# A change to a kernel

A Trainium2 kernel in raw Bass. Each change is traced through the code before it is run; then its result is given, and at the end why.

## The inputs

From the reference program:

~~~python
kernel_name = 'mk_gnn_ffn_d1_gnn_r64_5c7ece'
~~~

The reference program's inputs, by name, type and shape:

~~~text
x: float32 [20000, 256]
src: int32 [10000]
dst: int32 [10000]
edge_attr_3: float32 [10000, 3]
edge_attr_8: float32 [10000, 8]
L0_gnn_fc_w1: float32 [8, 64]
L0_gnn_fc_w2: float32 [64, 320]
L0_gnn_lin_w0: float32 [64, 64]
L0_gnn_lin_w1: float32 [64, 64]
L0_ffn_gate_w: float32 [256, 8]
L0_ffn_gate_b: float32 [8]
L0_ffn_w1: float32 [8, 256, 1024]
L0_ffn_b1: float32 [8, 1024]
L0_ffn_w2: float32 [8, 1024, 256]
L0_ffn_b2: float32 [8, 256]
~~~

## The kernel

This version passes the check below. Parts that the changes do not touch are left out, as marked.

~~~python
from contextlib import ExitStack
import numpy as np
import concourse.bass as bass
from concourse import mybir
ALU = mybir.AluOpType
ACT = mybir.ActivationFunctionType
AX = mybir.AxisListType
F32 = mybir.dt.float32
F32R = mybir.dt.float32r
BF16 = mybir.dt.bfloat16
I32 = mybir.dt.int32
U32 = mybir.dt.uint32
P = 128
D = 256
MUL = 64
NN, NE = 20000, 10000
GT = 4
GR = GT * P
NG = -(-NN // GR)
NT = NG * GT
ROWS = NG * GR
EG = -(-NE // GR)
EPAD = EG * GR
NEXP, HID = 8, 1024
# ... lines 25 to 35 stand in the diff
    def __init__(self, engine, sem, spare=None):
        self.engine, self.sem, self.base, self.n, self.spare = engine, sem, 0, 0, spare
    def apart(self):
        self.engine.sem_inc(self.spare, 1)
    def mark(self, ins):
        ins.then_inc(self.sem, 1)
        self.n += 1
        return ins
    def wait(self, back=0):
        self.engine.wait_ge(self.sem, self.base + (self.n - back))
    def link(self, ins):
        self.mark(ins)
        self.wait()
        if self.spare is not None:
            self.apart()
    def enter(self, base):
        self.base, self.n = base, 0
class Constants:
    def __init__(self, ctx, nc, io):
        self.io = io
        self.tiles = {}
        for name, shape in (
            ("ident", [P, P]),
            ("gate_w", [P, 2, NEXP]),
            ("gate_b", [P, NEXP]),
            ("valid", [P, NT]),
# ... lines 62 to 68 stand in the diff
            ("b1", [P, NEXP, HID // P]),
        ):
            self.tiles[name] = ctx.enter_context(nc.sbuf_tensor(f"c_{name}", shape, F32))
        self.loaded = ctx.enter_context(nc.semaphore("constants_loaded"))
    def load(self, sp):
        for name, tile in self.tiles.items():
            sp.dma_start(tile[:], self.io[name]).then_inc(self.loaded, 16)
    def wait(self, engine):
        engine.wait_ge(self.loaded, 16 * len(self.tiles))
    def __getitem__(self, name):
        return self.tiles[name]
def edge_and_node_block(nc, io, x1, constants):
# ... lines 81 to 84 left out
    SLOTS = 14
# ... lines 86 to 89 left out
    with ExitStack() as ctx:
        def sb(name, shape, dt=F32):
            return ctx.enter_context(nc.sbuf_tensor(name, shape, dt))
        def ps(name, shape, dt=F32):
            return ctx.enter_context(nc.psum_tensor(name, shape, dt))
        def sem(name):
            return ctx.enter_context(nc.semaphore(name))
        src = sb("src", [P, EG * GT], I32)
        dst_col = sb("dst_col", [P, EG * GT], I32)
# ... lines 99 to 153 left out
        ps_h = ps("ps_h", [MUL, GR])
# ... lines 155 to 178 left out
        y_ready = sem("y_ready")
# ... lines 180 to 195 left out
        def _(sp):
# ... lines 197 to 202 left out
            def load_embedding(g):
                sp.dma_start(emb[g % 2][:], io["emb"][g]).then_inc(emb_in[g % 2], 16)
            def load_receivers(g):
                sp.dma_start(dst_row[g % 2][:], dst_v[g:g + 1].broadcast_to([P, GR])).then_inc(dst_in[g % 2], 16)
# ... lines 207 to 214 left out
            sp.dma_start(src[:], io["src_tiles"]).then_inc(edges_in, 16)
            sp.dma_start(edge_vec[:], io["vec_tiles"]).then_inc(edges_in, 16)
            load_chunk(0)
            sp.dma_start(dst_col[:], io["dst_tiles"]).then_inc(tables_in, 16)
# ... lines 219 to 241 left out
            constants.wait(sp)
# ... lines 243 to 323 left out
        def _(act):
            def rows_by_direction(g, tiles):
# ... lines 326 to 329 left out
                if GT - 1 in tiles:
                    ins.then_inc(y_ready, 1)
            def normalised_rows(g):
# ... lines 333 to 335 left out
                for t in range(GT):
                    ins = nc.scalar.activation(y[g % 2][:, t, 0, :], rows[g][:, t, :], ACT.Identity,
                                               bias=edge_shift[g % 4][:, t:t + 1],
                                               scale=edge_rstd[g % 4][:, t:t + 1])
                ins.then_inc(y_first, 1)
            def radial_hidden(g):
# ... lines 342 to 344 left out
                nc.scalar.activation(hidden[:], ps_h[:], ACT.Silu, scale=8 ** -0.5).then_inc(hidden_ready, 1)
# ... lines 346 to 349 left out
            def add_own_rows(c):
# ... lines 351 to 356 left out
                for t in range(CT):
                    m = slice(first + t, first + t + 1)
                    ins = nc.scalar.activation(xin[h][:, t], xin[h][:, t], ACT.Identity,
                                               bias=node_bias[n % 4][:, m], scale=node_scale[n % 4][:, m])
# ... lines 361 to 378 left out
            for tile, name in ((fc1, "fc1"), (fc2, "fc2"), (trash, "trash"), (lin, "lin"), (upper, "upper")):
                act.dma_start(tile[:], io[name]).then_inc(tables_in, 16)
# ... lines 381 to 413 left out
        def _(pe):
            def radial_first(g):
# ... lines 416 to 418 left out
                nc.tensor.matmul(ps_h[:], fc1[:], emb[g % 2][:], start=True, stop=True).then_inc(ps_h_ready, 1)
# ... lines 420 to 459 left out
        def _(v):
            chain = Chain(v, dve_step)
            tt, ts = nc.vector.tensor_tensor, nc.vector.tensor_scalar
# ... lines 463 to 506 left out
            def receivers(g):
# ... lines 508 to 511 left out
                for t in range(GT):
                    ins = nc.vector.scalar_tensor_tensor(
# ... lines 514 to 521 left out
                tt(upd_row[:, GT * g:GT * (g + 1)], pick[:], trash[:], ALU.add).then_inc(row_ready, 1)
            def messages(g, between=None):
                h = g % 2
                v.wait_ge(y_ready, g + 1)
# ... lines 526 to 538 left out
                chain.wait(3)
# ... lines 540 to 546 left out
                chain.wait(3)
                chain.mark(tt(tmp_d[:], tmp_f[:], w(3), ALU.mult))
                chain.mark(tt(tmp_g[:], tmp_b[:], tmp_c[:], ALU.add))
                chain.wait(2)
                chain.mark(tt(vec(tmp_h), vec(tmp_a), w3(4), ALU.mult))
                chain.wait(2)
                chain.mark(tt(msg[h][:, :, :MUL], tmp_e[:], tmp_d[:], ALU.add))
                chain.wait(1)
                tt(msg[h][:, :, MUL:].rearrange("p t (i u) -> p t u i", i=3), vec(tmp_g), vec(tmp_h),
                   ALU.add).then_inc(msg_ready, 1)
            def step(g):
                receivers(g)
                if g + 1 < STEPS:
                    node_coefs(BATCH[4 * g + 2])
                    node_statistics(4 * g + 4)
                    messages(g, 4 * g + 5)
                    edge_statistics(g + 3)
                    node_coefs(BATCH[4 * g + 4])
                    edge_coefs(g + 2)
                    node_statistics(4 * g + 6)
                    node_statistics(4 * g + 7)
                else:
                    if g + 1 == STEPS:
                        node_coefs(BATCH[NC - 1])
                    messages(g)
                    edge_statistics(g + 3)
                    edge_coefs(g + 2)
            def directions():
                stt = nc.vector.scalar_tensor_tensor
                chain.link(ts(root_bits[:], edge_len[:].bitcast(I32), 1, None, ALU.logical_shift_right))
                chain.link(ts(root[:].bitcast(I32), root_bits[:], -1.0, float(MAGIC), ALU.mult, ALU.add))
                for _ in range(4):
                    chain.link(stt(out=root_t[:], in0=root[:], scalar=-0.5, in1=edge_len[:], op0=ALU.mult, op1=ALU.mult))
                    chain.link(tt(root_u[:], root_t[:], root[:], ALU.mult))
                    chain.link(stt(out=root[:], in0=root_u[:], scalar=1.5, in1=root[:], op0=ALU.add, op1=ALU.mult))
                chain.link(tt(root_t[:], edge_len[:], root[:], ALU.mult))
                chain.link(ts(root_u[:], root_t[:], 1e-9, None, ALU.add))
                chain.link(nc.vector.reciprocal(root_t[:], root_u[:]))
                tt(edge_dir[:], edge_vec[:], root_t[:].unsqueeze(2).broadcast_to([P, EG * GT, 3]),
                   ALU.mult).then_inc(dir_ready, 1)
            v.wait_ge(edges_in, 32)
            chain.link(tt(edge_sq[:], edge_vec[:], edge_vec[:], ALU.mult))
            chain.link(nc.vector.tensor_reduce(edge_len[:], edge_sq[:], AX.X, ALU.add))
            chain.link(ts(edge_vec[:], edge_vec[:], 3 ** 0.5, None, ALU.mult))
            directions()
            v.wait_ge(tables_in, 96)
            for n, f in enumerate((2 ** -0.5, 3 ** -0.5, 3 ** -0.5, 6 ** -0.5, 6 ** -0.5)):
                ins = ts(fc2[:, n * MUL:(n + 1) * MUL], fc2[:, n * MUL:(n + 1) * MUL], f / 8, None, ALU.mult)
# ... lines 595 to 597 left out
            chain.link(nc.vector.tensor_copy(dst_f[:], dst_col[:]))
            chain.link(tt(dst_less_trash[:].rearrange("p (g t) -> p g t", t=GT),
                          dst_f[:].rearrange("p (g t) -> p g t", t=GT),
                          trash[:].unsqueeze(1).broadcast_to([P, EG, GT]), ALU.subtract))
            ts(lin[:], lin[:], 1 / (16 * 8), None, ALU.mult).then_inc(lin_scaled, 1)
            node_statistics(1)
            node_coefs(0)
            edge_coefs(0)
            edge_statistics(1)
            node_coefs(1)
            edge_coefs(1)
            node_statistics(2)
            node_statistics(3)
# ... lines 611 to 617 stand in the diff
    KT = NT // V
    CG = 2
    NCO = NG // CG
    CC = CG * GT
    with ExitStack() as ctx:
        def sb(name, shape, dt=F32):
            return ctx.enter_context(nc.sbuf_tensor(name, shape, dt))
        def ps(name, shape, dt=F32):
            return ctx.enter_context(nc.psum_tensor(name, shape, dt))
        def sem(name):
            return ctx.enter_context(nc.semaphore(name))
# ... lines 629 to 637 left out
        put_trash = sb("put_trash", [P, BT + NST])
        row_bits = sb("row_bits", [P, NST + 2 * BT], I32)
        tile_bits = sb("tile_bits", [P, NST + 2 * BT], I32)
        ident = constants["ident"]
        gate_w = constants["gate_w"]
        gate_b = constants["gate_b"]
# ... lines 644 to 649 left out
        valid = constants["valid"]
        tile_no = constants["tile_no"]
        row_no = constants["row_no"]
        falling = constants["falling"]
        thresholds = constants["thresholds"]
        before_f = constants["before"]
        before = sb("before", [P, P], BF16)
        ones = sb("ones", [P, P], BF16)
        ones_row = constants["ones_row"]
        iota = constants["iota"]
# ... lines 660 to 665 left out
        first = sb("first", [P, NT], BF16)
        chosen = sb("chosen", [P, NT, NEXP], BF16)
        total = sb("total", [P, NEXP, NT])
        upto = sb("upto", [P, NEXP, NT])
        place = sb("place", [P, NT, NEXP])
        rank = sb("rank", [P, NT])
# ... lines 672 to 685 stand in the diff
        slot_tile = sb("slot_tile", [P, NT], BF16)
        slot_row = sb("slot_row", [P, NT], BF16)
        token_row = sb("token_row", [P, NST])
        token = sb("token", [P, NST])
        empty = sb("empty", [P, NST])
        with ExitStack() as of_load:
            def load_sb(name, shape, dt=F32):
                return of_load.enter_context(nc.sbuf_tensor(name, shape, dt))
            rows = load_sb("rows", [P, U, GT, D])
# ... lines 695 to 711 left out
        step_dve = sem("step_dve")
# ... lines 713 to 735 left out
        slots_ready = sem("slots_ready")
# ... lines 737 to 744 left out
        def _(sp):
# ... lines 746 to 749 left out
            sp.dma_start(put_trash[:], io["put_trash"]).then_inc(trash_in, 16)
# ... lines 751 to 760 left out
            sp.wait_ge(weights.b2_in, 16)
        @block.gpsimd
        def _(pool):
            chain = Chain(pool, step_pool)
            tt, ts = nc.gpsimd.tensor_tensor, nc.gpsimd.tensor_scalar
            def coefs(n):
# ... lines 767 to 770 left out
                chain.wait(1)
                chain.mark(tt(square[:], half_gap[:], half_gap[:], ALU.mult))
                chain.wait(1)
# ... lines 774 to 779 left out
                ts(stat[:, t, 1], centre[:], -1.0, None, ALU.mult).then_inc(coef_ready, 1)
# ... lines 781 to 827 left out
        def _(pe):
            def turn(g):
                pe.wait_ge(rows_in[g % U], 16 * (g // U + 1))
                if g >= 2:
                    pe.wait_ge(xt_dve, g - 1)
                for c in range(2):
                    for t in range(GT):
                        ins = nc.tensor.transpose(ps_t[g % 2][:, c, t * P:(t + 1) * P],
                                                  rows[:, g % U, t, c * P:(c + 1) * P], ident[:])
                ins.then_inc(turned, 1)
# ... lines 838 to 894 left out
        def _(v):
            chain = Chain(v, step_dve)
            tt, ts, stt, red = (nc.vector.tensor_tensor, nc.vector.tensor_scalar,
# ... lines 898 to 903 left out
            def turned_half(g):
# ... lines 905 to 907 left out
                tt(xt_lo[g % 2][:], ps_t[g % 2], xt_hi[g % 2][:].bitcast(F32), ALU.subtract).then_inc(xt_dve, 1)
            nc.vector.memset(mean_of[:], 1 / D).then_inc(mean_ready, 1)
# ... lines 910 to 915 left out
            chain.link(tt(centred[:], gate_w[:], ps_mean[:, :NEXP].unsqueeze(1).broadcast_to([P, 2, NEXP]),
                          ALU.subtract))
            chain.link(nc.vector.tensor_copy(gate_parts[:, :, 0], centred[:]))
            tt(gate_parts[:, :, 1], centred[:], gate_parts[:, :, 0].bitcast(F32), ALU.subtract).then_inc(gate_ready, 1)
# ... lines 920 to 924 left out
            def over_experts(x):
                return x.unsqueeze(2).broadcast_to([P, NT, NEXP])
            def over_tokens(x):
                return x[:].unsqueeze(1).broadcast_to([P, NT, NEXP])
            v.wait_ge(logits_taken, NG)
            chain.mark(tt(logits[:], raw_logits[:, :, :NEXP], raw_logits[:, :, NEXP:], ALU.add))
            v.wait_ge(coef_ready, NCO)
            chain.wait()
            chain.link(tt(below[:], logits[:], over_experts(stat[:, :, 0]), ALU.mult))
            chain.link(tt(logits[:], below[:], over_tokens(gate_b), ALU.add))
            chain.link(red(best[:], logits[:], AX.X, ALU.max))
            chain.link(tt(is_best[:], logits[:], over_experts(best[:]), ALU.is_equal))
            chain.link(tt(score[:], is_best[:], over_tokens(falling_b), ALU.mult))
            chain.link(red(first[:], score[:], AX.X, ALU.max))
            chain.mark(tt(chosen[:], score[:], over_experts(first[:]), ALU.is_equal))
            chain.wait()
            tt(chosen[:, NN // P:], chosen[:, NN // P:],
               valid[:, NN // P:].unsqueeze(2).broadcast_to([P, NT - NN // P, NEXP]),
               ALU.mult).then_inc(chosen_ready, 1)
            tt(below[:], logits[:], over_experts(best[:]), ALU.subtract).then_inc(below_ready, 1)
            v.wait_ge(total_ready, 1)
            for e in range(NEXP):
                ins = nc.vector.tensor_tensor_scan(upto[:, e], ones_row[:], total[:, e], 0.0, ALU.mult, ALU.add)
            chain.link(ins)
# ... lines 949 to 993 stand in the diff
                        .unsqueeze(2).broadcast_to([P, V // Q, n, Q]))
            def places(n):
                return iota_q[:, :n].unsqueeze(1).broadcast_to([P, V // Q, n, Q])
            for k in range(KT):
                h = k % 2
                if k >= 2:
                    v.wait_ge(table_step, k - 1)
                tt(in_row[h][:], places(P), by_slot(slot_row, k, P), ALU.is_equal).then_inc(in_row_ready, 1)
                tt(in_tile[h][:], places(NST), by_slot(slot_tile, k, NST), ALU.is_equal).then_inc(in_tile_ready, 1)
# ... lines 1003 to 1005 left out
                if k == 1:
                    v.wait_ge(power_ready, 1)
                    chain.link(red(power_sum[:], logits[:], AX.X, ALU.add))
                    nc.vector.reciprocal(stat[:, :, 2], power_sum[:]).then_inc(prob_kept, 1)
            v.wait_ge(table_step, KT)
            chain.link(nc.vector.tensor_copy(token_row[:], ps_row[:, :NST]))
            chain.link(stt(out=token[:], in0=ps_tile[:, :NST], scalar=float(P), in1=token_row[:], op0=ALU.mult,
                           op1=ALU.add))
            chain.mark(ts(empty[:], token[:], 0.0, float(ROWS), ALU.is_equal, ALU.mult))
            chain.mark(nc.vector.memset(idx_row[:], ROWS - 1))
            v.wait_ge(trash_in, 16)
            chain.mark(ts(put_row[:, :BT], put_trash[:, :BT], -1.0, None, ALU.add))
            chain.wait()
            chain.link(stt(out=idx_row[:, :NST, 0], in0=token[:], scalar=-1.0, in1=empty[:], op0=ALU.add, op1=ALU.add))
            chain.link(stt(out=empty[:], in0=token[:], scalar=0.0, in1=put_trash[:, BT:], op0=ALU.is_equal,
                           op1=ALU.mult))
            chain.mark(stt(out=put_row[:, BT:], in0=token[:], scalar=-1.0, in1=empty[:], op0=ALU.add, op1=ALU.add))
            chain.mark(ts(row_bits[:], idx_row[:, :, 0], P - 1, None, ALU.bitwise_and))
            chain.link(ts(tile_bits[:], idx_row[:, :, 0], 7, None, ALU.logical_shift_right))
            chain.link(stt(out=idx_row[:, :, 1], in0=row_bits[:], scalar=float(NT), in1=tile_bits[:], op0=ALU.mult,
                           op1=ALU.add))
class Weights:
    W1 = 2 * HID
    COLS = W1 + HID // P * D
    CUT = 512
    CUTS = COLS // CUT
    def __init__(self, ctx, nc, io):
        def sb(name, dt):
            return ctx.enter_context(nc.sbuf_tensor(name, [P, self.COLS], dt))
# ... lines 1035 to 1038 left out
        self.hi_ready = ctx.enter_context(nc.semaphore("hi_ready"))
        self.lo_ready = ctx.enter_context(nc.semaphore("lo_ready"))
        self.spare = ctx.enter_context(nc.semaphore("w_spare"))
        self.b2 = ctx.enter_context(nc.sbuf_tensor("b2", [P, NEXP, D], F32))
        self.b2_row = io["b2"]
        self.b2_in = ctx.enter_context(nc.semaphore("b2_in"))
        self.w1 = io["w1"].rearrange("e (k p) f -> e p k f", p=P)
        self.w2 = io["w2"].rearrange("e (f p) c -> e p f c", p=P)
    def load_b2(self, sp):
        sp.dma_start(self.b2[:].rearrange("p e c -> p (e c)"),
                     self.b2_row.broadcast_to([P, NEXP * D])).then_inc(self.b2_in, 16)
    def load(self, sp, e):
        sp.dma_start(self.raw[:, :self.W1].rearrange("p (k f) -> p k f", k=2),
                     self.w1[e]).then_inc(self.raw_in[0], 16)
        sp.dma_start(self.raw[:, self.W1:].rearrange("p (f c) -> p f c", c=D),
                     self.w2[e]).then_inc(self.raw_in[1], 16)
    def cut(self, n):
        return slice(n * self.CUT, (n + 1) * self.CUT)
    def split_high(self, nc, act, e, s, n):
        act.wait_ge(self.raw_in[n * self.CUT // self.W1], 16 * e + 16)
        nc.scalar.copy(self.hi[s][:, self.cut(n)], self.raw[:, self.cut(n)]).then_inc(self.hi_ready, 1)
    def split_low(self, engine, tensor_tensor, e, s, n):
        engine.wait_ge(self.raw_in[n * self.CUT // self.W1], 16 * e + 16)
        engine.wait_ge(self.hi_ready, self.CUTS * e + (n + 1))
# ... lines 1063 to 1069 stand in the diff
    W1 = weights.W1
    CUTS = weights.CUTS
    with ExitStack() as ctx:
        def sb(name, shape, dt=F32):
            return ctx.enter_context(nc.sbuf_tensor(name, shape, dt))
        def ps(name, shape, dt=F32):
            return ctx.enter_context(nc.psum_tensor(name, shape, dt))
        def sem(name):
            return ctx.enter_context(nc.semaphore(name))
        w_hi, w_lo = weights.hi, weights.lo
        hi_ready, lo_ready = weights.hi_ready, weights.lo_ready
        b1, b2, ident = constants["b1"], weights.b2, constants["ident"]
        idx_now = sb("idx_now", [P, BT, 2], I32)
        put_now = sb("put_now", [P, BT], I32)
        xg = sb("xg", [P, BT, D])
        sg = sb("sg", [P, BT, 4])
        xn = sb("f_xn", [P, BT, D])
        x_hi = sb("x_hi", [P, 2, BR], F32R)
        x_lo = sb("x_lo", [P, 2, BR], F32R)
        h_all = [sb(f"h_all{h}", [P, 2, BR]) for h in range(2)]
        h_hi = sb("h_hi", [P, KF, BR], F32R)
        h_lo = sb("h_lo", [P, KF, BR], F32R)
        prob_next = sb("prob_next", [P, BT])
        prob = sb("prob", [P, BT])
        zero_row = sb("zero_row", [1, 512], F32R)
        y_sum = sb("y_sum", [P, BT, D])
        y_all = sb("y_all", [P, BT, D])
        finite = sb("finite", [P, BT, D], I32)
        positive = sb("positive", [P, BT, D])
        negative = sb("negative", [P, BT, D])
        clean = sb("clean", [P, BT, D])
        ps_h = ps("f_ps_h", [P, SLOTS, 512])
        ps_y = ps("f_ps_y", [P, 4, D])
# ... lines 1103 to 1113 left out
        x_hi_ready = sem("x_hi_ready")
        x_lo_ready = sem("x_lo_ready")
# ... lines 1116 to 1119 left out
        h_lo_ready = sem("h_lo_ready")
        y_ready = sem("f_y_ready")
        y_sum_ready = sem("y_sum_ready")
        y_all_ready = sem("y_all_ready")
        parts_ready = sem("parts_ready")
        infinite_ready = sem("infinite_ready")
# ... lines 1126 to 1132 stand in the diff
            sp.wait_ge(hi_ready, CUTS)
            sp.wait_ge(lo_ready, CUTS)
            weights.load(sp, 1)
            with sp.Fori(0, NEXP - 2) as e:
                sp.wait_ge(hi_ready, CUTS * e + 2 * CUTS)
                sp.wait_ge(lo_ready, CUTS * e + 2 * CUTS)
                weights.load(sp, e + 2)
            sp.wait_ge(hi_ready, CUTS * NEXP)
            sp.wait_ge(lo_ready, CUTS * NEXP)
            weights.load(sp, NEXP - 1)
            for n in range(2):
                sp.wait_ge(weights.raw_in[n], 16 * (NEXP + 1))
        @block.gpsimd
        def _(pool):
            def gather(b):
                pool.wait_ge(idx_ready, b + 1)
                pool.sem_inc(spare_pool, 1)
                for i in range(BT):
                    nc.gpsimd.indirect_dma_start(
                        xg[:, i, :], None, out,
                        bass.IndirectOffsetOnAxis(idx_now[:, i, 0:1].bitcast(U32), 0),
                        bounds_check=ROWS - 1).then_inc(gathered, 16)
                    nc.gpsimd.indirect_dma_start(
                        sg[:, i, :], None, io["stat"],
                        bass.IndirectOffsetOnAxis(idx_now[:, i, 1:2].bitcast(U32), 0),
                        bounds_check=P * NT - 1).then_inc(gathered, 16)
            def add_rows(b):
                pool.wait_ge(clean_ready, b + 2)
                pool.sem_inc(spare_pool, 1)
                for i in range(BT):
                    nc.gpsimd.indirect_dma_start(
                        out, bass.IndirectOffsetOnAxis(put_now[:, i:i + 1].bitcast(U32), 0),
                        clean[:, i, :], None, bounds_check=ROWS + GR - 1, compute_op=ALU.add,
                    ).then_inc(written, 16)
            gather(0)
            nc.gpsimd.memset(y_all[:], 0.0).then_inc(cleared, 1)
            pool.wait_ge(cleared, 1)
            pool.dma_start(io["spare"], y_all[:, 0, :]).then_inc(written, 16)
# ... lines 1171 to 1177 stand in the diff
                pool.sem_inc(spare_pool, 1)
                gather(b + 2)
                add_rows(b - 1)
            add_rows(blocks - 1)
            pool.wait_ge(written, 16 * BT * blocks + (16 * BT + 16))
            pool.wait_ge(gathered, 32 * BT * blocks + 64 * BT)
        @block.scalar
        def _(act):
            def indices(b):
                nc.scalar.copy(idx_now[:], idx_row[:, bass.ds(BT * b, BT), :]).then_inc(idx_ready, 1)
            def normalise(b):
                act.wait_ge(gathered, 32 * BT * b + 32 * BT)
                act.sem_inc(spare_act, 1)
                indices(b + 1)
                for i in range(BT):
                    ins = nc.scalar.activation(xn[:, i], xg[:, i], ACT.Identity,
                                               bias=sg[:, i, 1:2], scale=sg[:, i, 0:1])
                ins.then_inc(xn_ready, 1)
            def keep_prob():
                nc.scalar.copy(prob_next[:], sg[:, :, 2]).then_inc(prob_next_ready, 1)
# ... lines 1198 to 1217 stand in the diff
            indices(0)
            act.wait_ge(cleared, 1)
            act.sem_inc(y_all_ready, 1)
# ... lines 1221 to 1229 stand in the diff
                        normalise(b + 1)
# ... lines 1231 to 1249 stand in the diff
                pe.wait_ge(xn_ready, b + 1)
                for i in range(BT):
                    for c in range(2):
# ... lines 1253 to 1272 stand in the diff
                            ins = nc.tensor.matmul(ps_y[:, i], x[:, f, i * P:(i + 1) * P], weights[s][:, w],
# ... lines 1274 to 1310 stand in the diff
                v.sem_inc(spare_dve, 1)
                nc.vector.tensor_copy(prob[:], prob_next[:]).then_inc(prob_ready, 1)
            def find_infinite(b):
                v.wait_ge(y_all_ready, b + 2)
                v.wait_ge(clean_ready, b + 1)
                v.sem_inc(spare_dve, 1)
                ts(positive[:], y_all[:], LARGEST, 1e4, ALU.is_gt, ALU.mult).then_inc(parts_ready, 1)
                ts(negative[:], y_all[:], -LARGEST, -1e4, ALU.is_lt, ALU.mult).then_inc(parts_ready, 1)
                ts(finite[:], y_all[:], 0.0, 0.0, ALU.mult, ALU.is_equal).then_inc(parts_ready, 1)
            def add_infinities(b):
                v.wait_ge(parts_ready, 3 * b + 6)
                v.wait_ge(written, 16 * BT * b + (16 * BT + 16))
                v.sem_inc(spare_dve, 1)
                nc.vector.tensor_copy(put_now[:], put_row[:, bass.ds(BT * b + BT, BT)])
                tt(clean[:], positive[:], negative[:], ALU.add).then_inc(infinite_ready, 1)
            def keep_finite(b):
                v.wait_ge(infinite_ready, b + 2)
                v.sem_inc(spare_dve, 1)
                nc.vector.copy_predicated(clean[:], finite[:], y_all[:]).then_inc(clean_ready, 1)
            nc.vector.memset(zero_row[:].bitcast(F32), 0.0).then_inc(zero_ready, 1)
            v.sem_inc(y_sum_ready, 1)
            v.sem_inc(h_lo_ready, 2)
# ... lines 1333 to 1363 stand in the diff
def build(nc, io, out):
    with ExitStack() as ctx:
        def table(name, shape):
            return ctx.enter_context(nc.sbuf_tensor(name, shape, I32))
        constants = Constants(ctx, nc, io)
        edge_and_node_block(nc, io, out, constants)
# ... lines 1370 to 1378 stand in the diff
    own = np.arange(GR)
    xp = np.concatenate([x, np.zeros((ROWS - NN, D), f)])
    srcp = np.concatenate([src, np.zeros(pad, np.int32)]).astype(np.int32)
    dstp = np.concatenate([dst, (ROWS + np.arange(NE, EPAD) % GR)]).astype(np.int32)
    ea3p = np.concatenate([ea3, np.zeros((pad, 3), f)])
    ea8p = np.concatenate([ea8, np.zeros((pad, 8), f)])
    lin = np.zeros((D, D), f)
# ... lines 1386 to 1389 left out
    t = np.arange(NT)
    p = np.arange(P)[:, None]
    return {
        "gate_w": w["L0_ffn_gate_w"].reshape(2, P, NEXP).transpose(1, 0, 2),
        "gate_b": np.broadcast_to(w["L0_ffn_gate_b"], (P, NEXP)),
        "w1": w["L0_ffn_w1"],
        "w2": w["L0_ffn_w2"],
        "b1": w["L0_ffn_b1"].reshape(NEXP, HID // P, P).transpose(2, 0, 1),
        "b2": w["L0_ffn_b2"].reshape(1, NEXP * D),
        "ident": np.eye(P, dtype=f),
        "valid": (t * P + p < NN).astype(f),
# ... lines 1401 to 1407 stand in the diff
        "ones_row": np.ones((P, NT), f),
        "x": xp,
        "dst": dstp,
        "src_tiles": srcp.reshape(-1, P).T,
        "dst_tiles": dstp[:EG * GR].reshape(-1, P).T,
        "vec_tiles": ea3p.reshape(-1, P, 3).transpose(1, 0, 2),
        "emb": ea8p.reshape(-1, GR, 8).transpose(0, 2, 1),
        "trash": (ROWS + own).reshape(GT, P).T.astype(f),
        "upper": (own[None] >= np.arange(P)[:, None]).astype(f),
        "lin": lin.reshape(2, P, D).transpose(1, 0, 2),
# ... lines 1418 to 1420 left out
def kernel(x, src, dst, edge_attr_3, edge_attr_8, **w):
# ... lines 1422 to 1424 left out
    w = {k: np.asarray(a) for k, a in w.items()}
    arrays = layout(*(np.asarray(a) for a in (x, src, dst, edge_attr_3, edge_attr_8)), w)
    arrays = {k: np.ascontiguousarray(a) for k, a in arrays.items()}
    io = {k: nc.dram_tensor(f"in_{k}", a.shape, mybir.dt.from_np(a.dtype), kind="ExternalInput").ap()
          for k, a in arrays.items()}
    out = nc.dram_tensor("out", (ROWS + GR, D), F32, kind="ExternalOutput").ap()
    io["stat"] = nc.dram_tensor("stat_rows", (P * NT, 4), F32).ap()
    io["spare"] = nc.dram_tensor("spare", (P, D), F32).ap()
    build(nc, io, out)
    r = run_bass_kernel_spmd(nc, [{f"in_{k}": a for k, a in arrays.items()}], core_ids=[0])
    return r.results[0]["out"][:NN]
~~~

## The check

Each version is built for the chip and then run in the instruction-level simulator with its race detector on. The run must end, and the outputs must be finite and agree with the reference within bounds. A version can fail by a data race, a semaphore race, a deadlock, NaN or inf, wrong values, a read of memory that it has not written, or a refusal by the build. The simulator fills memory that was never written with NaN and refuses most reads of bytes that still belong to an earlier tile. The race detector takes semaphore waits and drains, with what follows from them, as order. Queue order serves between TensorE's matmuls and transposes, except in the row-tile case below; on another engine it does not order a compute instruction's write after an earlier compute instruction's read, whatever the distance. It also counts as data races, when nothing orders them, two engines on one PSUM bank and 32-partition quadrant, reads included; two matmuls from different row tiles of one tiling mode into one bank and quadrant; and two Pool instructions in which different Q7 cores both read or both write the same 16 partitions, the cores being counted from each operand's start partition. A wait on an engine's compute instruction covers its earlier compute instructions. Most reads of SBUF or PSUM bytes last written under another tensor's name are refused, padding included.

## Change 1, to the kernel above

~~~diff
--- before.py
+++ after.py
@@ -25,11 +25,13 @@
 CAP = -(-5 * NN // (4 * NEXP))
 BT = 3
 BR = BT * P
-EB = -(-CAP // BR)
+ET = -(-CAP // P)
+EB = ET // BT + 1
 NB = NEXP * EB
 EST = EB * BT
 NST = NEXP * EST
 LEAST = 3
+LEAST_TILES = 8
 EPS = 1e-5
 LARGEST = float(np.finfo(np.float32).max)
 class Chain:
@@ -62,7 +64,7 @@
             ("tile_no", [P, NT]),
             ("row_no", [P, 1]),
             ("falling", [P, NEXP]),
-            ("thresholds", [P, EB]),
+            ("thresholds", [P, ET]),
             ("before", [P, P]),
             ("iota", [P, 256]),
             ("ones_row", [P, NT]),
@@ -611,7 +613,7 @@
             edge_statistics(2)
             for g in range(EG):
                 step(g)
-def routing_block(nc, io, x1, idx_row, put_row, first_block, weights, constants):
+def routing_block(nc, io, x1, idx_row, put_row, first_block, first_wide, weights, constants):
     U = 4
     V = 16
     Q = 4
@@ -672,14 +674,24 @@
         rank_i = sb("rank_i", [P, NT], I32)
         high_i = sb("high_i", [P, NT], I32)
         low_i = sb("low_i", [P, NT], I32)
-        high = sb("high", [P, NT])
         low = sb("low", [P, NT])
         upto_end = sb("upto_end", [P, NEXP])
-        more = sb("more", [P, NEXP, EB])
-        blocks_sum = sb("blocks_sum", [P, NEXP])
+        more = sb("more", [P, NEXP, ET])
+        tiles_sum = sb("tiles_sum", [P, NEXP])
+        tiles_least = sb("tiles_least", [P, NEXP])
+        tiles = sb("tiles", [P, NEXP])
+        tiles_43 = sb("tiles_43", [P, NEXP], I32)
+        tiles_third = sb("tiles_third", [P, NEXP], I32)
         blocks = sb("blocks", [P, NEXP])
+        narrow = sb("narrow", [P, NEXP])
+        begin_narrow = sb("begin_narrow", [P, NEXP])
         last_block = sb("last_block", [P, NEXP])
         begin = sb("begin", [P, NEXP])
+        own_packed = sb("own_packed", [P, NT], I32)
+        own_block = sb("own_block", [P, NT], I32)
+        own_narrow = sb("own_narrow", [P, NT], I32)
+        half_i = sb("half_i", [P, NT], I32)
+        skipped = sb("skipped", [P, NT])
         begin_tile = sb("begin_tile", [P, NT])
         kept = sb("kept", [P, NT])
         shifted = sb("shifted", [P, NT])
@@ -949,45 +961,63 @@
             chain.mark(nc.vector.tensor_copy(upto_end[:], upto[:, :, NT - 1]))
             chain.mark(tt(total[:], upto[:], total[:], ALU.subtract))
             chain.wait(1)
-            chain.mark(tt(more[:], upto_end[:].unsqueeze(2).broadcast_to([P, NEXP, EB]),
-                          thresholds[:].unsqueeze(1).broadcast_to([P, NEXP, EB]), ALU.is_gt))
+            chain.mark(tt(more[:], upto_end[:].unsqueeze(2).broadcast_to([P, NEXP, ET]),
+                          thresholds[:].unsqueeze(1).broadcast_to([P, NEXP, ET]), ALU.is_gt))
             v.wait_ge(counted, 2)
             chain.wait(1)
             chain.mark(tt(place[:], total[:].rearrange("p e t -> p t e"),
                           ps_place[:, :NEXP * NT].rearrange("p (t e) -> p t e", e=NEXP), ALU.add))
             chain.wait(1)
-            chain.mark(red(blocks_sum[:], more[:], AX.X, ALU.add))
+            chain.mark(red(tiles_sum[:], more[:], AX.X, ALU.add))
             chain.wait(1)
             chain.mark(tt(place[:], place[:], chosen[:], ALU.mult))
             chain.wait(1)
-            chain.mark(ts(blocks[:], blocks_sum[:], float(LEAST), None, ALU.max))
+            chain.mark(ts(tiles_least[:], tiles_sum[:], float(LEAST_TILES), None, ALU.max))
             chain.wait(1)
             chain.mark(red(rank[:], place[:], AX.X, ALU.add))
             chain.wait(1)
+            chain.mark(stt(out=tiles[:], in0=tiles_least[:], scalar=9.0, in1=tiles_least[:], op0=ALU.is_equal,
+                           op1=ALU.add))
+            chain.wait(1)
+            chain.mark(nc.vector.tensor_copy(rank_i[:], rank[:]))
+            chain.wait(1)
+            chain.mark(ts(tiles_43[:], tiles[:], 43.0, None, ALU.mult))
+            chain.wait(1)
+            chain.mark(ts(high_i[:], rank_i[:], 7, None, ALU.logical_shift_right))
+            chain.wait(1)
+            chain.mark(ts(tiles_third[:], tiles_43[:], 7, None, ALU.logical_shift_right))
+            chain.mark(ts(low_i[:], rank_i[:], 127, None, ALU.bitwise_and))
+            chain.wait(1)
+            chain.mark(ts(blocks[:], tiles_third[:], 1.0, None, ALU.add))
+            chain.mark(ts(half_i[:], rank_i[:], 8, None, ALU.logical_shift_right))
+            chain.wait(1)
+            chain.mark(stt(out=narrow[:], in0=blocks[:], scalar=float(BT), in1=tiles[:], op0=ALU.mult, op1=ALU.subtract))
             chain.mark(nc.vector.tensor_tensor_scan(last_block[:], ones_row[:, :NEXP], blocks[:], 0.0,
                                                     ALU.mult, ALU.add))
-            chain.wait(1)
-            chain.mark(nc.vector.tensor_copy(rank_i[:], rank[:]))
+            chain.mark(stt(out=kept[:], in0=rank[:], scalar=float(CAP), in1=valid[:], op0=ALU.is_lt, op1=ALU.mult))
             chain.wait(1)
             chain.mark(tt(begin[:], last_block[:], blocks[:], ALU.subtract))
             chain.mark(nc.vector.tensor_copy(first_block[:, 1:], last_block[:1]))
             chain.mark(nc.vector.memset(first_block[:, :1], 0))
             chain.wait(2)
-            chain.mark(tt(place[:], chosen[:], over_tokens(begin), ALU.mult))
-            chain.mark(stt(out=kept[:], in0=rank[:], scalar=float(CAP), in1=valid[:], op0=ALU.is_lt, op1=ALU.mult))
-            chain.mark(ts(high_i[:], rank_i[:], 7, None, ALU.logical_shift_right))
-            chain.mark(ts(low_i[:], rank_i[:], 127, None, ALU.bitwise_and))
-            chain.wait(3)
+            chain.mark(stt(out=begin_narrow[:], in0=begin[:], scalar=4.0, in1=narrow[:], op0=ALU.mult, op1=ALU.add))
+            chain.mark(tt(first_wide[:], begin[:1], narrow[:1], ALU.add))
+            chain.mark(nc.vector.tensor_copy(low[:], low_i[:]))
+            chain.wait(2)
+            chain.mark(tt(place[:], chosen[:], over_tokens(begin_narrow), ALU.mult))
+            chain.wait(1)
+            chain.link(stt(out=shifted[:], in0=kept[:], scalar=-1000.0, in1=low[:], op0=ALU.mult, op1=ALU.add))
             chain.mark(red(begin_tile[:], place[:], AX.X, ALU.add))
-            chain.wait(2)
-            chain.mark(nc.vector.tensor_copy(high[:], high_i[:]))
-            chain.wait(2)
-            chain.mark(nc.vector.tensor_copy(low[:], low_i[:]))
-            chain.wait(1)
-            chain.mark(stt(out=slot_tile[:], in0=begin_tile[:], scalar=float(BT), in1=high[:], op0=ALU.mult, op1=ALU.add))
-            chain.wait(1)
-            chain.link(stt(out=shifted[:], in0=kept[:], scalar=-1000.0, in1=low[:], op0=ALU.mult, op1=ALU.add))
-            ts(slot_row[:], shifted[:], 1000.0, None, ALU.add).then_inc(slots_ready, 1)
+            chain.mark(ts(slot_row[:], shifted[:], 1000.0, None, ALU.add))
+            chain.wait(1)
+            chain.link(nc.vector.tensor_copy(own_packed[:], begin_tile[:]))
+            chain.mark(ts(own_narrow[:], own_packed[:], 3, None, ALU.bitwise_and))
+            chain.mark(ts(own_block[:], own_packed[:], 2, None, ALU.logical_shift_right))
+            chain.wait(1)
+            chain.mark(tt(skipped[:], half_i[:], own_narrow[:], ALU.min))
+            chain.wait(1)
+            chain.link(stt(out=begin_tile[:], in0=own_block[:], scalar=float(BT), in1=high_i[:], op0=ALU.mult, op1=ALU.add))
+            tt(slot_tile[:], begin_tile[:], skipped[:], ALU.add).then_inc(slots_ready, 1)
             v.wait_ge(slots_ready, 1)
             def by_slot(x, k, n):
                 return (x[:, V * k:V * (k + 1)].rearrange("p (b q) -> p b q", q=Q)
@@ -1063,7 +1093,7 @@
         engine.sem_inc(self.spare, 1)
         tensor_tensor(self.lo[s][:, self.cut(n)], self.raw[:, self.cut(n)], self.hi[s][:, self.cut(n)].bitcast(F32),
                       ALU.subtract).then_inc(self.lo_ready, 1)
-def expert_block(nc, io, out, idx_row, put_row, first_block, weights, constants):
+def expert_block(nc, io, out, idx_row, put_row, first_block, first_wide, weights, constants):
     KF = HID // P
     KJ = KF // 2
     SLOTS = 4
@@ -1126,7 +1156,10 @@
         clean_ready = sem("clean_ready")
         def bounds(engine, e):
             return (engine.value_load(first_block[0:1, bass.ds(e, 1)], min_val=0, max_val=NB - LEAST),
+                    engine.value_load(first_wide[0:1, bass.ds(e, 1)], min_val=1, max_val=NB - LEAST + 1),
                     engine.value_load(first_block[0:1, bass.ds(e + 1, 1)], min_val=LEAST, max_val=NB))
+        def last_bound(engine):
+            return engine.value_load(first_block[0:1, NEXP:NEXP + 1], min_val=LEAST * NEXP, max_val=NB)
         block = ctx.enter_context(nc.Block())
         @block.sync
         def _(sp):
@@ -1171,7 +1204,7 @@
             pool.wait_ge(xn_ready, 1)
             pool.wait_ge(prob_next_ready, 1)
             gather(1)
-            blocks = bounds(pool, NEXP - 1)[1]
+            blocks = last_bound(pool)
             with pool.Fori(0, blocks) as b:
                 pool.wait_ge(xn_ready, b + 2)
                 pool.wait_ge(prob_next_ready, b + 2)
@@ -1198,20 +1231,20 @@
             def take_high(b):
                 act.wait_ge(turned, b + 1)
                 nc.scalar.copy(x_hi[:], ps_x[:, :, :BR]).then_inc(x_hi_ready, 1)
-            def relu(e, b, f):
+            def relu(e, b, f, n):
                 act.wait_ge(h_ready, KF * b + (f + 1))
                 act.wait_ge(h_lo_ready, KJ * b + (f // 2 + 1))
                 act.sem_inc(spare_act, 1)
-                nc.scalar.activation(h_hi[:, f], ps_h[:, f % SLOTS, :BR], ACT.Relu, bias=b1[:, e, f:f + 1])
-                nc.scalar.activation(h_all[f // 2 % 2][:, f % 2], ps_h[:, f % SLOTS, :BR], ACT.Relu,
+                nc.scalar.activation(h_hi[:, f, :n * P], ps_h[:, f % SLOTS, :n * P], ACT.Relu, bias=b1[:, e, f:f + 1])
+                nc.scalar.activation(h_all[f // 2 % 2][:, f % 2, :n * P], ps_h[:, f % SLOTS, :n * P], ACT.Relu,
                                      bias=b1[:, e, f:f + 1]).then_inc(h_taken, 1)
-            def scale_rows(b):
+            def scale_rows(b, n):
                 act.wait_ge(y_sum_ready, b + 2)
                 act.wait_ge(prob_ready, b + 1)
                 act.wait_ge(parts_ready, 3 * b + 3)
                 act.wait_ge(clean_ready, b + 1)
                 act.sem_inc(spare_act, 1)
-                for i in range(BT):
+                for i in range(n):
                     ins = nc.scalar.activation(y_all[:, i], y_sum[:, i], ACT.Copy, scale=prob[:, i:i + 1])
                 ins.then_inc(y_all_ready, 1)
             act.sem_inc(h_taken, SLOTS)
@@ -1221,9 +1254,9 @@
             normalise(0)
             keep_prob()
             take_high(0)
-            def step(e, b, split=None):
+            def step(e, b, n, split=None):
                 for f in range(KF):
-                    relu(e, b, f)
+                    relu(e, b, f, n)
                     if f == 3:
                         act.wait_ge(turned, b + 1)
                         act.sem_inc(spare_act, 1)
@@ -1231,19 +1264,19 @@
                         act.wait_ge(prob_ready, b + 1)
                         act.sem_inc(spare_act, 1)
                         keep_prob()
-                    if split is not None and f % 2:
-                        s, half = split
-                        weights.split_high(nc, act, e + 1, s, half * KJ + f // 2)
+                    if split is not None:
+                        weights.split_high(nc, act, e + 1, split, f)
                 take_high(b + 1)
-                scale_rows(b)
+                scale_rows(b, n)
             with act.Fori(0, NEXP // 2) as pair:
                 for s in range(2):
                     e = 2 * pair + s
-                    start, end = bounds(act, e)
-                    step(e, start, (1 - s, 0))
-                    step(e, start + 1, (1 - s, 1))
-                    with act.Fori(start + 2, end) as b:
-                        step(e, b)
+                    start, wide, end = bounds(act, e)
+                    with act.Fori(start, wide) as b:
+                        step(e, b, 2)
+                    step(e, wide, BT, 1 - s)
+                    with act.Fori(wide + 1, end) as b:
+                        step(e, b, BT)
         @block.tensor
         def _(pe):
             def turn(b):
@@ -1253,20 +1286,20 @@
                         ins = nc.tensor.transpose(ps_x[:, c, i * P:(i + 1) * P], xn[:, i, c * P:(c + 1) * P],
                                                   ident[:])
                 ins.then_inc(turned, 1)
-            def up(b, s, f):
+            def up(b, s, f, tiles):
                 pe.wait_ge(h_taken, KF * b + (f + 1))
                 n = 0
                 for c in range(2):
                     w = slice(c * HID + f * P, c * HID + (f + 1) * P)
                     for weights, x in ((w_hi, x_hi), (w_hi, x_lo), (w_lo, x_hi)):
-                        ins = nc.tensor.matmul(ps_h[:, f % SLOTS, :BR], weights[s][:, w], x[:, c],
+                        ins = nc.tensor.matmul(ps_h[:, f % SLOTS, :tiles * P], weights[s][:, w], x[:, c, :tiles * P],
                                                start=n == 0, stop=n == 5)
                         n += 1
                 ins.then_inc(h_ready, 1)
-            def down(b, s, j):
+            def down(b, s, j, tiles):
                 pe.wait_ge(h_taken, KF * b + (2 * j + 2 + SLOTS))
                 pe.wait_ge(h_lo_ready, KJ * b + (j + 3))
-                for i in range(BT):
+                for i in range(tiles):
                     for f in (2 * j, 2 * j + 1):
                         w = slice(W1 + f * D, W1 + (f + 1) * D)
                         for n, (x, weights) in enumerate(((h_hi, w_hi), (h_hi, w_lo), (h_lo, w_hi))):
@@ -1274,37 +1307,42 @@
                                                    start=i == 2 and f == 0 and n == 0,
                                                    stop=f == KF - 1 and n == 2 and i > 0)
                 return ins
+            def step(e, b, s, tiles):
+                pe.wait_ge(hi_ready, CUTS * e + CUTS)
+                pe.wait_ge(lo_ready, CUTS * e + CUTS)
+                pe.wait_ge(x_hi_ready, b + 1)
+                pe.wait_ge(x_lo_ready, b + 1)
+                for f in range(KF):
+                    up(b, s, f, tiles)
+                pe.wait_ge(y_sum_ready, b + 1)
+                nc.tensor.matmul(ps_y[:, :2].rearrange("p i c -> p (i c)"), zero_row[:, :P], zero_row[:],
+                                 start=True, stop=False)
+                for j in range(KJ):
+                    ins = down(b, s, j, tiles)
+                    if j == 0:
+                        turn(b + 1)
+                ins.then_inc(y_ready, 1)
             turn(0)
             pe.wait_ge(zero_ready, 1)
             with pe.Fori(0, NEXP // 2) as pair:
                 for s in range(2):
                     e = 2 * pair + s
-                    start, end = bounds(pe, e)
-                    with pe.Fori(start, end) as b:
-                        pe.wait_ge(hi_ready, CUTS * e + CUTS)
-                        pe.wait_ge(lo_ready, CUTS * e + CUTS)
-                        pe.wait_ge(x_hi_ready, b + 1)
-                        pe.wait_ge(x_lo_ready, b + 1)
-                        for f in range(KF):
-                            up(b, s, f)
-                        pe.wait_ge(y_sum_ready, b + 1)
-                        nc.tensor.matmul(ps_y[:, :2].rearrange("p i c -> p (i c)"), zero_row[:, :P], zero_row[:],
-                                         start=True, stop=False)
-                        for j in range(KJ):
-                            ins = down(b, s, j)
-                            if j == 0:
-                                turn(b + 1)
-                        ins.then_inc(y_ready, 1)
+                    start, wide, end = bounds(pe, e)
+                    with pe.Fori(start, wide) as b:
+                        step(e, b, s, 2)
+                    with pe.Fori(wide, end) as b:
+                        step(e, b, s, BT)
         @block.vector
         def _(v):
             tt, ts = nc.vector.tensor_tensor, nc.vector.tensor_scalar
             def take_low(b):
                 v.wait_ge(x_hi_ready, b + 1)
                 tt(x_lo[:], ps_x[:, :, :BR], x_hi[:].bitcast(F32), ALU.subtract).then_inc(x_lo_ready, 1)
-            def split_hidden(b, j):
+            def split_hidden(b, j, n):
                 pair = slice(2 * j, 2 * j + 2)
                 v.wait_ge(h_taken, KF * b + (2 * j + 2 + SLOTS))
-                tt(h_lo[:, pair], h_all[j % 2][:], h_hi[:, pair].bitcast(F32), ALU.subtract).then_inc(h_lo_ready, 1)
+                tt(h_lo[:, pair, :n * P], h_all[j % 2][:, :, :n * P], h_hi[:, pair, :n * P].bitcast(F32),
+                   ALU.subtract).then_inc(h_lo_ready, 1)
             def next_prob(b):
                 v.wait_ge(prob_next_ready, b + 1)
                 v.wait_ge(y_all_ready, b + 1)
@@ -1333,31 +1371,32 @@
             for n in range(CUTS):
                 weights.split_low(v, tt, 0, 0, n)
             take_low(0)
-            def step(e, b, split=None):
+            def step(e, b, n, split=None):
                 next_prob(b)
                 find_infinite(b - 1)
                 for j in range(KJ):
-                    split_hidden(b, j)
+                    split_hidden(b, j, n)
                     if split is not None:
-                        s, half = split
-                        weights.split_low(v, tt, e + 1, s, half * KJ + j)
+                        weights.split_low(v, tt, e + 1, split, 2 * j)
+                        weights.split_low(v, tt, e + 1, split, 2 * j + 1)
                     if j == 0:
                         add_infinities(b - 1)
                     if j == 1:
                         keep_finite(b - 1)
                 take_low(b + 1)
                 v.wait_ge(y_ready, b + 1)
-                tt(y_sum[:], ps_y[:, :BT], b2[:, bass.ds(e, 1)].broadcast_to([P, BT, D]),
+                tt(y_sum[:, :n], ps_y[:, :n], b2[:, bass.ds(e, 1)].broadcast_to([P, n, D]),
                    ALU.add).then_inc(y_sum_ready, 1)
             with v.Fori(0, NEXP // 2) as pair:
                 for s in range(2):
                     e = 2 * pair + s
-                    start, end = bounds(v, e)
-                    step(e, start, (1 - s, 0))
-                    step(e, start + 1, (1 - s, 1))
-                    with v.Fori(start + 2, end) as b:
-                        step(e, b)
-            blocks = bounds(v, NEXP - 1)[1]
+                    start, wide, end = bounds(v, e)
+                    with v.Fori(start, wide) as b:
+                        step(e, b, 2)
+                    step(e, wide, BT, 1 - s)
+                    with v.Fori(wide + 1, end) as b:
+                        step(e, b, BT)
+            blocks = last_bound(v)
             find_infinite(blocks - 1)
             add_infinities(blocks - 1)
             keep_finite(blocks - 1)
@@ -1370,9 +1409,10 @@
         idx_row = table("idx_row", [P, NST + 2 * BT, 2])
         put_row = table("put_row", [P, BT + NST])
         first_block = table("first_block", [1, NEXP + 1])
+        first_wide = table("first_wide", [1, NEXP])
         weights = Weights(ctx, nc, io)
-        routing_block(nc, io, out, idx_row, put_row, first_block, weights, constants)
-        expert_block(nc, io, out, idx_row, put_row, first_block, weights, constants)
+        routing_block(nc, io, out, idx_row, put_row, first_block, first_wide, weights, constants)
+        expert_block(nc, io, out, idx_row, put_row, first_block, first_wide, weights, constants)
 def layout(x, src, dst, ea3, ea8, w):
     f = np.float32
     pad = EPAD - NE
@@ -1401,7 +1441,7 @@
         "tile_no": np.broadcast_to(t, (P, NT)).astype(f),
         "row_no": (p + 1).astype(f),
         "falling": np.broadcast_to(NEXP - np.arange(NEXP), (P, NEXP)).astype(f),
-        "thresholds": np.broadcast_to(BR * np.arange(EB), (P, EB)).astype(f),
+        "thresholds": np.broadcast_to(P * np.arange(ET), (P, ET)).astype(f),
         "put_trash": ROWS + 1 + (np.arange(BT + NST) % BT * P + p).astype(f),
         "before": (np.arange(P) > p).astype(f),
         "iota": np.broadcast_to(np.arange(256), (P, 256)).astype(f),
~~~

### Trace

1. The diff, in order:
 - Constants: ET, a new EB, LEAST_TILES.
 - `thresholds` is widened to ET. `first_wide` is passed in.
 - Routing tiles: `high` goes. `tiles_least`, `tiles`, `tiles_43`, `tiles_third`, `narrow`, `begin_narrow`, `own_*`, `half_i` and `skipped` arrive.
 - The DVE chain that makes `first_block`, `first_wide`, `slot_tile` and `slot_row` is rewritten.
 - `bounds` gives three values, and `last_bound` is new.
 - ScalarE: `relu`, `scale_rows` and `step` take a width, and all eight high splits sit in the block `wide`.
 - TensorE: `up`, `down` and `step` take a width, in two loops.
 - VectorE: `split_hidden`, `step` and `y_sum` take a width, with two low splits per j.
 - `build` makes the `first_wide` table, and the layout changes `thresholds`.

2. Constants. CAP = 3125, so ET = 25 and EB = 25//3+1 = 9, since the old ceil(3125/384) is also 9. NB = 72 and NST = 216 stay. Thresholds 0, 128, ..., 3072 with `is_gt` count ceil(n/128), at most 25.

3. Is `(43*T)>>7` the same as T//3?
 - T=8: 344>>7 = 2, 3 blocks, narrow 9-8 = 1.
 - T=10: 430>>7 = 3, 4 blocks, narrow 2.
 - T=11: 473>>7 = 3, narrow 1.
 - T=12: 516>>7 = 4, 5 blocks, narrow 3.
 - T=24: 1032>>7 = 8, 9 blocks, narrow 3.
 - T=25: 1075>>7 = 8, 9 blocks, narrow 2.
 - T=9 is turned into 10 by `is_equal` plus `add`.
 Narrow is 1 to 3, and at least two wide blocks remain in every case.

4. Do the value bounds hold? For `first_wide`, a last expert of 3 blocks has begin at most 69 and narrow 1, giving 70. With 4 blocks it is 68+2, with 5 blocks 67+3. The maximum NB-LEAST+1 = 70 fits, and T=9 would have given 71, which explains its removal. The minimum is 0+1. `last_bound` is 24 to 72. Indices: `step(e, wide, ...)` reaches `indices(b + 2)`, 3*72+3 = 219, inside 222. The last loop has b ≤ 71, so 3*73+3 = 222, just inside.

5. Does the slot formula match what the experts read? Slot = 3*begin + h + min(rank>>8, narrow), with h = rank>>7. For narrow 2: h = 0,1,2,3,4 gives 0,1,3,4,6. Slots 2 and 5 are the unused third tiles, and h=4 opens the first wide block. At the top, rank 3124 has h=24, skip 2, slot 26 of 27. The packed value 4*begin+narrow is at most 4*69+3 and sits in F32 `place`; `& 3` and `>> 2` recover both parts. BF16 `slot_tile` holds kept values up to 215 exactly. Dropped tokens may round, but `shifted`+1000 stays near 1000 and matches no row.

6. DVE chain, numbering marks from `upto_end` = 1, where `wait(k)` covers n-k:
 - 3 `more` needs 1, covered. 4 `place` needs 2, covered. 5 `tiles_sum` needs 3. 6 needs 4. 7 `tiles_least` needs 5. 8 `rank` needs 6. 9 `tiles` needs 7. 10 `rank_i` needs 8. 11 `tiles_43` needs 9. 12 `high_i` needs 10. Each preceding `wait(1)` covers exactly that.
 - 13 `tiles_third` needs 11, and 14 `low_i` needs 10. `wait(1)` at n=14 covers 13, so 15 `blocks` is safe; 16 `half_i` needs 10.
 - `wait(1)` at 16 covers 15, for 17 `narrow` and 18 the scan. 19 `kept` needs 8.
 - `wait(1)` at 19 covers 18, for 20 `begin` and 21 `first_block`. 22 is the memset.
 - `wait(2)` at 22 covers 20, for 23 and 24. 25 `low` needs 14.
 - `wait(2)` at 25 covers 23, so 26 may read `begin_narrow`; it overwrites `place`, whose reader 8 has finished.

7. Second half. `wait(1)` at 26 covers 25, so the linked `shifted` has `low` and `kept`. The link empties the chain, so `red(begin_tile)` sees 26. 29 `slot_row` reads `shifted`, which is finished. `wait(1)` at 29 covers 28, and `own_packed` is linked. 31 `own_narrow` and 32 `own_block` follow; `wait(1)` covers 31 before `skipped`. Then `wait(1)` at 33 covers 32 before the linked rewrite of `begin_tile`, whose earlier reader was linked. `slot_tile` reads finished operands, and `v.wait_ge(slots_ready, 1)` covers its own write. The bit operations act on I32 with whole immediates; the rest are ordinary fp32 arithmetic.

8. `first_wide` is written as row 0, from `begin[:1]` and `narrow[:1]`, finished by the later links. It is read under the same name in the next block, as `first_block` is.

9. Weight splits. CUTS = 4096/512 = 8 = KF, so f = 0..7 gives all cuts in order, and VectorE's 2j, 2j+1 gives all eight. Could the split overwrite weights that TensorE still reads? `hi[1-s]` belongs to expert e-1. The split follows `relu(e, b, 0, n)`, which waits `h_ready` at 8b+1, an increment that TensorE makes after all blocks of e-1; matmuls complete in order. `split_low` follows a wait on `hi_ready`, itself behind that relu. Closed.

10. Can the two engines block each other? At j=1 VectorE needs cut 3, made at f=3 after `normalise(b + 1)`. That waits for `gather(b+1)`, issued in Pool iteration b-1 after `add_rows(b-3)`, which needs `clean_ready` b-1; `keep_finite(b-2)`, in block b-1, has already brought it to b. ScalarE's f=4 needs `h_lo_ready` 4b+3, which `split_hidden(b, 0)` gives with the starting 2. f=6 needs `split_hidden(b, 1)`, which needs only relu 3 and earlier VectorE work. No cycle. TensorE's first block of e+1 waits for 8(e+1)+8, all produced in the wide block of e. Expert 8's dummy splits wait for raw count 144, and nine loads give 144.

11. Narrow blocks in PSUM. `ps_y` gives tiles 0 and 1 the first bank, and the zero matmul with `start=True` clears it. With tiles=2 the `i==2` start is never issued and bank 1 is not read. In a later wide block i=2, f=0, n=0 starts bank 1 afresh. Per the Trainium skill's PSUM page, that start clears bits in its own bank only, so tiles 0 and 1 keep theirs.

12. Does a narrow block read unwritten bytes? `h_hi`, `h_all` and `h_lo` are written and read to 256 columns. `y_sum[:, :2]` matches `scale_rows`. `find_infinite` reads all of `y_all`; its third tile is stale or zero from `memset(y_all)`, finite after cleaning. `add_rows` sends it to put rows ROWS+256.., since that slot's token is 0 and `put_trash` applies; these rows fall outside `[:NN]`. The gather for that slot uses ROWS-1, a legal row.

13. Counts per block: `h_taken` 8, `h_lo_ready` 4, `y_ready` 1, `y_sum_ready` 1, `y_all_ready` 1, whatever the width. All three engines traverse start..end once: narrow loop, then wide blocks. SBUF grows by roughly 3.3 KiB per partition, and the full total cannot be formed here.

14. Weighing. No race, cycle or mapping error is found. The riskiest new access is the third tile of `y_all` in a narrow block, closed by the `memset` and the trash row in `put_row`. The next is the overwrite of `hi[1-s]`, closed by `act.wait_ge(h_ready, KF * b + (f + 1))`. Space and register use in the build are the remaining doubt. The forecast is a pass.

Verdict before the run: it passes the check (chance of passing: 87 in 100).

### Result

The version passed the check. It also gave the right result on a Trainium2 chip.

## Why change 1 passed

A near version failed with a data race:

~~~text
RaceCondition: Single-core race (core 0)
READ(low) without proper synchronization with prior op WRITE(low) which is DVE instruction #1183, but this READ is only synchronized with DVE instructions through #1181.
Prior Instruction I-6335 : DVE TensorCopy out=[dt.float32@low_set:[[160, 128], [1, 160]]] in=[dt.int32@low_i_set:[[160, 128], [1, 160]]]  update:S[step_dve]++1
[cut]
~~~

From that version to this one:

~~~diff
--- before.py
+++ after.py
@@ -1006,4 +1006,5 @@
             chain.wait(2)
             chain.mark(tt(place[:], chosen[:], over_tokens(begin_narrow), ALU.mult))
+            chain.wait(1)
             chain.link(stt(out=shifted[:], in0=kept[:], scalar=-1000.0, in1=low[:], op0=ALU.mult, op1=ALU.add))
             chain.mark(red(begin_tile[:], place[:], AX.X, ALU.add))
~~~

The likeliest place to break was `low`, copied only after `begin_narrow` and `first_wide` in the rewritten vector chain. Counting marks from `upto_end` as 1, `begin_narrow` is 23, `first_wide` 24, the copy into `low` 25 and the product into `place` 26. The `chain.wait(2)` after the copy covers only 23, enough for `place`. The added `chain.wait(1)` after mark 26 covers 25, so the linked `shifted` may read `low`.

The near version lacks only that line. Its message names the write of `low` as DVE #1183 and says that the read is synchronized through #1181. #1183 is mark 25, so #1181 is mark 23, exactly what the older wait covers. The message names the read by its buffer; `shifted` is the first reader of `low` after the copy.

The deciding rule comes from the check and the message: a VectorE read needs a wait that covers the earlier VectorE write, or an explicit drain between them. The Trainium skill's VectorE page agrees that the pipeline drain does not make same-engine read-after-write safe. It also measured that one intervening DVE op removes the stale read, and here `place` intervenes, so harm on a chip from the near version is unclear and not run. This version also gave the right result on a chip.

The trace in hindsight. The forecast was right. Step 7 decided it: "`wait(1)` at 26 covers 25", the very line the near version lacks; step 6 counts the marks up to it correctly.

Step 4 is false where it says "T=9 would have given 71". Seven earlier experts take at most 9 blocks each, so the last begins at 63 at most, and a narrow count of 3 gives 66. What T=9 would change is the shape: 4 blocks, 3 narrow, one wide. The pass does not depend on it.

Step 13 left the full SBUF total open, and step 14 left space and register use open; the successful build settles both for this version. The 3.3 KiB growth recounts to 3360 bytes.

To carry over. When a VectorE chain with waits of the form "all but the last k marks" is reordered, number the marks again and check every operand of each reader against the newest mark covered, including a copy placed just before an unrelated instruction.
